# A change to a kernel

A Trainium2 kernel in Tile for eight cores. Each change is traced through the code before it is run; then its result is given, and at the end why.

## The inputs

From the reference program:

~~~python
kernel_name = 'mk_pixart_resid_d1_seqx_r8_bc4d80'
~~~

The reference program's inputs, by name, type and shape, before any split over the cores:

~~~text
x: bfloat16 [16, 128, 128]
ctx_1024: bfloat16 [16, 128, 128]
cond_1024: bfloat16 [16, 128]
L0_xcond_fusion_W: bfloat16 [128, 256]
L0_xcond_fusion_b: bfloat16 [128]
L0_xcond_ln_gamma: bfloat16 [128]
L0_xcond_ln_beta: bfloat16 [128]
L0_ffn_Wq: bfloat16 [128, 128]
L0_ffn_bq: bfloat16 [128]
L0_ffn_Wk: bfloat16 [128, 128]
L0_ffn_bk: bfloat16 [128]
L0_ffn_Wv: bfloat16 [128, 128]
L0_ffn_bv: bfloat16 [128]
L0_ffn_Wo: bfloat16 [128, 128]
L0_ffn_bo: bfloat16 [128]
L0_ffn_router_w: bfloat16 [128, 1]
L0_ffn_router_b: bfloat16 [1]
L0_ffn_W1: bfloat16 [4, 128, 512]
L0_ffn_b1: bfloat16 [4, 512]
L0_ffn_W2: bfloat16 [4, 512, 128]
L0_ffn_b2: bfloat16 [4, 128]
L0_ffn_ln1_g: bfloat16 [128]
L0_ffn_ln1_b: bfloat16 [128]
L0_ffn_ln2_g: bfloat16 [128]
L0_ffn_ln2_b: bfloat16 [128]
~~~

## The kernel

This version passes the check below.

~~~python
import numpy as np
import ml_dtypes
from concourse import mybir
ACT = mybir.ActivationFunctionType
OP = mybir.AluOpType
AX = mybir.AxisListType
BF = mybir.dt.bfloat16
F16 = mybir.dt.float16
F32 = mybir.dt.float32
I32 = mybir.dt.int32
P = 128
EPS = 1e-5
NB = 2
BIG = 1e30
_CORES = ("core_a", "core_b", "hbm")
def input_shard_spec():
    return {"x": (_CORES, None, None)}
R_COND, R_GAM, R_BET, R_FB, R_BV, R_BO, R_RW, R_G1, R_B1, R_B2 = 0, 4, 5, 6, 7, 8, 9, 10, 11, 12
NA, NBV = 6, 7
NV = NA + NBV
def _consts():
    eye = np.eye(P, dtype=np.float32)
    cen = eye - 1.0 / P
    return np.concatenate([eye, cen, -cen], 1).astype(np.float16)
def _consts2():
    t = np.zeros((P, 3 * P), np.float32)
    t[0, 0:P] = 1.0
    for c in range(2):
        t[c, P + c * P:P + (c + 1) * P] = 1.0
    return t.astype(np.float16)
def _masks():
    t = np.zeros((P, 4, P), np.float32)
    for e in range(4):
        t[e, e] = -BIG
    return t.reshape(P, 4 * P).astype(ml_dtypes.bfloat16)
def _chunksel():
    t = np.zeros((P, 4, P), np.float32)
    for c in range(4):
        t[32 + c, c] = 1.0
    return t.reshape(P, 4 * P).astype(ml_dtypes.bfloat16)
def _headmask():
    t = np.zeros((P, 4, P), np.float32)
    for p in range(P):
        t[p, (p % 64) // 16] = 1.0
    return t.reshape(P, 4 * P).astype(ml_dtypes.bfloat16)
def _consts32():
    t = np.zeros((P, 8), np.float32)
    t[:4, 4] = [0, 1, 2, 3]
    return t
HOPS = {"PA": 197, "PD": 197, "DP": 176, "AP": 163, "AD": 152, "DA": 152, "DD": 127, "AA": 127, "AG": 61, "DG": 68,
        "GD": 70, "GA": 70, "GP": 110, "PP": 0, "GG": 60, "PG": 150}
class Sched:
    def __init__(self):
        self.free = {}
        self.events = {}
        self.units = {}
        self.fill = lambda f, st, dur: None
    def start(self, s, eng):
        return max(s[0] + (HOPS.get(s[4] + eng, 110) if s[4] else 0), self.free.get(eng, 0))
    def pick(self, s):
        y = s[1]
        if y[0] == "X":
            return min(((e, d) for e, d in y[1]), key=lambda o: self.start(s, o[0]) + o[1])
        return (y[1], y[2]) if y[0] == "F" else y
    def run(self, gens, starts, prio):
        live = []
        for i, g in enumerate(gens):
            s = [starts[i], None, g, prio[i], None]
            if self.advance(s, None):
                live.append(s)
        while live:
            moved = False
            for s in list(live):
                y = s[1]
                if y[0] == "W" and y[1] in self.events:
                    s[0], s[4] = max(s[0], self.events[y[1]]), None
                    moved = True
                    if not self.advance(s, None):
                        live.remove(s)
            if moved:
                continue
            for s in sorted(live, key=lambda s: s[0] + s[3]):
                if s[1][0] == "Q" and self.units[s[1][1]]:
                    u = min(self.units[s[1][1]])
                    self.units[s[1][1]].remove(u)
                    if u[0] > s[0]:
                        s[0], s[4] = u[0], None
                    moved = True
                    if not self.advance(s, u[1]):
                        live.remove(s)
                    break
            if moved:
                continue
            ready = [s for s in live if s[1][0] not in "WQ"]
            s = min(ready, key=lambda s: self.start(s, self.pick(s)[0]) + s[3])
            eng, dur = self.pick(s)
            st = self.start(s, eng)
            if eng == "P":
                self.fill(self.free.get(eng, 0), st, dur)
            self.free[eng] = st + dur
            if s[1][0] != "F":
                s[0], s[4] = st + dur, eng
            if not self.advance(s, eng):
                live.remove(s)
    def advance(self, s, val):
        try:
            y = s[2].send(val)
            while y[0] in "SR":
                if y[0] == "S":
                    self.events[y[1]] = s[0] + 150
                else:
                    self.units[y[1]].append((s[0] + 150, y[2]))
                y = next(s[2])
            s[1] = y
            return True
        except StopIteration:
            return False
def kernel(tc, ins, outs):
    nc = tc.nc
    out = outs[0]
    V, S, PE, G = nc.vector, nc.scalar, nc.tensor, nc.gpsimd
    ctab = nc.inline_tensor(_consts(), "ctab")
    ctab2 = nc.inline_tensor(_consts2(), "ctab2")
    ctab32 = nc.inline_tensor(_consts32(), "ctab32")
    cmask = nc.inline_tensor(_masks(), "cmask")
    csel = nc.inline_tensor(_chunksel(), "csel")
    hsel = nc.inline_tensor(_headmask(), "hsel")
    with tc.sbuf_pool(name="w", bufs=1) as wp, tc.sbuf_pool(name="t", bufs=2) as tp, tc.psum_pool(name="ps", bufs=1) as pp:
        def bank(i, name):
            return pp.tile([P, 512], F32, name=name, tag=f"k{i}", bufs=1)
        dz = wp.tile([P, 512], F16, name="dz")
        V.memset(dz[:], 0.0)
        warm = [bank(6, "warm0"), 0]
        def dummy(n):
            if warm[0] is not None:
                PE.matmul(warm[0][:, 0:n], lhsT=dz[:, 0:P], rhs=dz[:, 0:n], start=True, stop=True)
        pe_busy = []
        def fill(f, st, dur):
            if st > 2300:
                w0 = st - 3400
                have = sum(min(e, st) - max(s, w0) for s, e in pe_busy if e > w0)
                for _ in range(max(0, min(int((1900 - have) / 62), int((st - f) * 0.65 / 62)))):
                    dummy(P)
                    pe_busy.append((f, f + 62))
                    f += 62
            pe_busy.append((st, st + dur))
        x_t = wp.tile([P, NB, P], BF, name="x_t")
        nc.sync.dma_start(out=x_t[:], in_=ins["x"].rearrange("b s h -> s b h"))
        cc = wp.tile([P, 3 * P], F16, name="cc")
        nc.scalar.dma_start(out=cc[:], in_=ctab[:])
        ident, cen, cneg = (cc[:, i * P:(i + 1) * P] for i in range(3))
        wctx = wp.tile([P, 4, P], BF, name="wctx")
        nc.sync.dma_start(out=wctx[:], in_=ins["ctx_1024"][0:4].rearrange("l h i -> h l i"))
        vA = wp.tile([NA, P], BF, name="vA")
        vB = wp.tile([NBV, P], BF, name="vB")
        def vload(eng, nm, t, r):
            src = ins[nm]
            src = src[:].unsqueeze(0) if len(src.shape) == 1 else src[:, :].rearrange("a b -> b a")
            eng.dma_start(out=t[r:r + 1, :], in_=src)
        nc.sync.dma_start(out=vA[0:4, :], in_=ins["cond_1024"][0:4, :])
        vload(nc.scalar, "L0_xcond_ln_gamma", vA, R_GAM)
        vload(nc.scalar, "L0_xcond_ln_beta", vA, R_BET)
        S.preload_act_table_set("sigmoid_and_others")
        for i, nm in enumerate(("L0_xcond_fusion_b", "L0_ffn_bv", "L0_ffn_bo", "L0_ffn_router_w", "L0_ffn_ln1_g", "L0_ffn_ln1_b", "L0_ffn_ln2_b")):
            if i >= 4:
                vload(nc.sync, nm, vB, i)
        cc2 = wp.tile([P, 3 * P], F16, name="cc2")
        nc.sync.dma_start(out=cc2[:], in_=ctab2[:])
        onesr, sel2 = cc2[:, 0:P], cc2[:, P:3 * P]
        fw = wp.tile([P, 2, P], BF, name="fw")
        nc.sync.dma_start(out=fw[:], in_=ins["L0_xcond_fusion_W"].rearrange("h (d i) -> h d i", d=2))
        wqkvo = wp.tile([P, 4, P], BF, name="wqkvo")
        for i, nm in ((3, "L0_ffn_Wo"), (0, "L0_ffn_Wq"), (1, "L0_ffn_Wk"), (2, "L0_ffn_Wv")):
            nc.sync.dma_start(out=wqkvo[:, i, :], in_=ins[nm][:, :])
        c32 = wp.tile([P, 8], F32, name="c32")
        nc.sync.dma_start(out=c32[:], in_=ctab32[:])
        qkb = wp.tile([P, 2, 8, 16], BF, name="qkb")
        V.memset(qkb[:], 0.0)
        V.memset(qkb[0:2, 1, :, 8:9], 1.0)
        nc.sync.dma_start(out=qkb[0:2, 0, :, 0:8], in_=ins["L0_ffn_bq"].rearrange("(g h d) -> g h d", g=2, h=8))
        nc.sync.dma_start(out=qkb[0:2, 1, :, 0:8], in_=ins["L0_ffn_bk"].rearrange("(g h d) -> g h d", g=2, h=8))
        hm = wp.tile([P, 4, P], BF, name="hm")
        nc.sync.dma_start(out=hm[:].rearrange("p h k -> p (h k)"), in_=hsel[:])
        rb = wp.tile([4, 1], BF, name="rb")
        nc.sync.dma_start(out=rb[:], in_=ins["L0_ffn_router_b"][:].unsqueeze(0).broadcast_to([4, 1]))
        b1m = wp.tile([P, 4, P], BF, name="b1m")
        nc.sync.dma_start(out=b1m[:].rearrange("p e f -> p (e f)"), in_=cmask[:])
        nc.sync.dma_start(out=b1m[32:36, :, :], in_=ins["L0_ffn_b1"].rearrange("e (c f) -> c e f", c=4))
        nmr = []
        for b in range(NB):
            t = wp.tile([P, 4, P], BF, name=f"nmr{b}")
            nc.sync.dma_start(out=t[:].rearrange("p e f -> p (e f)"), in_=csel[:])
            nmr.append(t)
        b2r = wp.tile([P, P], BF, name="b2r")
        G.memset(b2r[:], 0.0)
        nc.sync.dma_start(out=b2r[0:4, :], in_=ins["L0_ffn_b2"][:, :])
        g2b = wp.tile([P, P], BF, name="g2b")
        nc.sync.dma_start(out=g2b[:], in_=ins["L0_ffn_ln2_g"][:].unsqueeze(0).broadcast_to([P, P]))
        w1 = wp.tile([P, 4, 512], BF, name="w1")
        nc.sync.dma_start(out=w1[:], in_=ins["L0_ffn_W1"].rearrange("e i f -> i e f"))
        w2 = wp.tile([P, 4, 4, P], BF, name="w2")
        nc.sync.dma_start(out=w2[:], in_=ins["L0_ffn_W2"].rearrange("e (c f) h -> f e c h", c=4))
        mhalf = wp.tile([P, 2], F32, name="mhalf")
        G.memset(mhalf[:], -0.5)
        epsc = wp.tile([P, 1], F32, name="epsc")
        G.memset(epsc[:], EPS)
        rows = wp.tile([P, 3, P], F16, name="rows")
        G.memset(rows[:], 0.0)
        wpad = wp.tile([P, 2, 16, 16], BF, name="wpad")
        G.memset(wpad[:], 0.0)
        rb32 = wp.tile([4, 1], F32, name="rb32")
        nmx, va, mks = [], [], []
        for b in range(NB):
            mks.append(wp.tile([P, P], BF, name=f"mk{b}"))
            G.memset(mks[b][:], 0.0)
            nmx.append(wp.tile([P, 2, 8, 16], BF, name=f"nmx{b}"))
            G.memset(nmx[b][:], 0.0)
            va.append(wp.tile([P, 16, 9], BF, name=f"va{b}"))
            G.memset(va[b][:, :, 8:9], 1.0)
        msched = tc.manual_schedule(engines={mybir.EngineType.PE, mybir.EngineType.Activation, mybir.EngineType.DVE, mybir.EngineType.Pool})
        msched.__enter__()
        for _ in range(7):
            dummy(512)
        mvs = wp.tile([P, NB, 2], F32, name="mvs")
        vex = wp.tile([P, NB], F32, name="vex")
        rsx = wp.tile([P, NB], F32, name="rsx")
        xT = wp.tile([P, NB, P], F16, name="xT")
        xhT = wp.tile([P, NB, P], F16, name="xhT")
        wT = wp.tile([P, 4, P], BF, name="wT")
        vc = wp.tile([P, NV], F32, name="vc")
        vcb = wp.tile([P, NV], BF, name="vcb")
        nub = wp.tile([P, 4], F32, name="nub")
        gam = vc[:, R_GAM:R_GAM + 1]
        betb = vcb[:, R_BET:R_BET + 1]
        wg = wp.tile([P, 3, P], F16, name="wg")
        cg = wp.tile([P, P], F16, name="cg")
        ub = wp.tile([P, 4], F32, name="ub")
        cbr = wp.tile([P, P], F16, name="cbr")
        V.memset(cbr[:], 0.0)
        pw = bank(7, "pw")
        def xln(b):
            st = tp.tile([P, 6], F32, name=f"stx{b}")
            yield "D", 202
            V.bn_stats(out=st[:], in_=x_t[:, b, :])
            yield "D", 75
            V.bn_aggr(out=mvs[:, b, :], in_=st[:])
            yield "D", 69
            V.tensor_scalar(out=vex[:, b:b + 1], in0=mvs[:, b, 1:2], scalar1=EPS, scalar2=None, op0=OP.add)
            yield "G", 505
            G.tensor_tensor(out=rsx[:, b:b + 1], in0=vex[:, b:b + 1], in1=mhalf[:, 0:1], op=OP.pow)
            yield "S", f"xpow{b}"
            xh = tp.tile([P, P], F16, name=f"xh{b}")
            yield "D", 223
            V.tensor_scalar(out=xh[:], in0=x_t[:, b, :], scalar1=mvs[:, b, 0:1], scalar2=rsx[:, b:b + 1], op0=OP.subtract, op1=OP.mult)
            pt = bank(2 * b, f"pt{b}")
            yield "P", 110
            PE.matmul(pt[:, 0:P], lhsT=xh[:], rhs=ident, start=True, stop=True)
            yield "D", 198
            V.tensor_copy(out=xhT[:, b, :], in_=pt[:, 0:P])
            yield from layer0(b)
            yield "S", f"gates{b}"
        def prep_w0():
            yield "P", 440
            for l in range(4):
                PE.matmul(pw[:, l * P:(l + 1) * P], lhsT=wctx[:, l, :], rhs=ident, start=True, stop=True)
            yield "A", 158
            S.copy(out=wT[:, 0, :], in_=pw[:, 0:P])
            pv = bank(5, "pv")
            yield "P", 30
            PE.matmul(pv[:, 0:NA], lhsT=vA[:], rhs=ident[0:NA, 0:NA], start=True, stop=True)
            yield "D", 75
            V.tensor_copy(out=vc[:, 0:NA], in_=pv[:, 0:NA])
            yield "D", 69
            V.tensor_scalar(out=nub[:, 0:1], in0=vc[:, 0:1], scalar1=-1.0, scalar2=None, op0=OP.mult)
            yield "D", 69
            V.tensor_copy(out=vcb[:, 0:NA], in_=vc[:, 0:NA])
            yield from prep_gru()
        def prep_dma():
            yield "W", "xpow1"
            for i, nm in enumerate(("L0_xcond_fusion_b", "L0_ffn_bv", "L0_ffn_bo", "L0_ffn_router_w")):
                yield "G", 510
                vload(nc.gpsimd, nm, vB, i)
        def prep_vb():
            yield "W", "vb"
            yield "P", 30
            pv = bank(7, "pv2")
            PE.matmul(pv[:, 0:NBV], lhsT=vB[:], rhs=ident[0:NBV, 0:NBV], start=True, stop=True)
            yield "D", 75
            V.tensor_copy(out=vc[:, NA:NV], in_=pv[:, 0:NBV])
            yield "D", 69
            V.tensor_copy(out=vcb[:, NA:NV], in_=vc[:, NA:NV])
        def prep_gru():
            yield "A", 300
            S.copy(out=wT[:, 1:4, :], in_=pw[:, P:4 * P].rearrange("p (l h) -> p l h", l=3))
            yield "D", 160
            V.tensor_scalar(out=cg[:], in0=cen, scalar1=gam, scalar2=None, op0=OP.mult)
            yield "D", 230
            V.tensor_scalar(out=wg[:], in0=wT[:, 1:4, :], scalar1=gam, scalar2=None, op0=OP.mult)
            pb = bank(7, "pb")
            yield "P", 120
            for l in range(1, 4):
                PE.matmul(pb[:, l:l + 1], lhsT=wT[:, l, :], rhs=betb, start=True, stop=True)
            PE.matmul(pb[0:1, P:2 * P], lhsT=betb, rhs=cen, start=True, stop=True)
            yield "D", 70
            V.tensor_tensor(out=ub[:, 1:4], in0=pb[:, 1:4], in1=vc[:, 1:4], op=OP.add)
            yield "D", 70
            V.tensor_scalar(out=nub[:, 1:4], in0=ub[:, 1:4], scalar1=-1.0, scalar2=None, op0=OP.mult)
            yield "D", 200
            V.tensor_copy(out=cbr[0:1, :], in_=pb[0:1, P:2 * P])
            yield "S", "wgru"
        bankB = {}
        hcrF = {}
        def gates(b, d, l, pu, i):
            a = tp.tile([P, P], F32, name=f"a{b}{d}", tag=f"a{b}{d}")
            ac = tp.tile([P, P], F32, name=f"ac{b}{d}", tag=f"ac{b}{d}")
            th = tp.tile([P, P], F32, name=f"th{b}{d}", tag=f"th{b}{d}")
            nb_ = tp.tile([P, P], F32, name=f"nb{b}{d}", tag=f"nb{b}{d}")
            yield "A", 251
            S.activation(out=a[:], in_=pu, func=ACT.Sigmoid, bias=nub[:, l:l + 1], scale=-1.0)
            yield "F", "D", 135
            V.tensor_scalar(out=ac[:], in0=a[:], scalar1=1e-8, scalar2=None, op0=OP.max)
            yield "A", 251
            S.activation(out=th[:], in_=pu, func=ACT.Tanh, bias=ub[:, l:l + 1] if l else vc[:, 0:1], scale=1.0)
            yield "R", "u", i
            yield "D", 202
            V.scalar_tensor_tensor(out=nb_[:], in0=a[:], scalar=1.0, in1=th[:], op0=OP.subtract, op1=OP.mult)
            return ac, nb_
        def after(b, d, l, ac, nb_, hprev):
            g = 2 * b + d
            h = tp.tile([P, P], F16, name=f"h{b}{d}", tag=f"h{b}{d}")
            rv = slice(None, None, -1) if d else slice(None)
            pB = bankB[g]
            ft, tk = pB[:, 2 * P:3 * P], pB[:, 0:P]
            if l > 0:
                yield "F", "P", 264
                PE.matmul(ft, lhsT=cg[:], rhs=hprev[:], start=True, stop=False)
                PE.matmul(ft, lhsT=cbr[:], rhs=onesr, start=False, stop=False)
                PE.matmul(tk, lhsT=hprev[:], rhs=cg[:], start=False, stop=False)
                PE.matmul(tk, lhsT=onesr, rhs=cbr[:], start=False, stop=False)
            yield "D", 316
            V.tensor_tensor_scan(out=h[:, rv], data0=ac[:, rv], data1=nb_[:, rv], initial=0.0, op0=OP.mult, op1=OP.add)
            yield "P", 132
            PE.matmul(ft, lhsT=cneg, rhs=h[:], start=(l == 0), stop=False)
            PE.matmul(tk, lhsT=h[:], rhs=cneg, start=False, stop=True)
            jk = tp.tile([P, P + 1], BF, name=f"jk{b}{d}", tag=f"jk{b}{d}")
            ve = tp.tile([P, 1], F32, name=f"ve{b}{d}", tag=f"ve{b}{d}")
            r = tp.tile([P, 1], F16, name=f"r{b}{d}", tag=f"r{b}{d}")
            hs = tp.tile([P, P], F32, name=f"hs{b}{d}", tag=f"hs{b}{d}")
            yield "A", 251
            S.activation(out=jk[:], in_=pB[:, 0:P + 1], func=ACT.Square, scale=P ** -0.5, accum_out=ve[:])
            yield "F", "A", 158
            S.copy(out=hs[:], in_=ft)
            yield "G", 505
            G.tensor_tensor(out=r[:], in0=ve[:], in1=mhalf[:, 0:1], op=OP.pow)
            i = yield "Q", "u"
            yield "P", 66
            pu = bank(i, f"pr{b}{d}{l}")
            PE.matmul(pu[:, 0:P], lhsT=r[:, 0:1].broadcast_to([P, P]), rhs=ident, start=True, stop=True)
            hn = tp.tile([P, P], F16, name=f"hcr{b}{d}", tag=f"hcr{b}{d}")
            yield "D", 202
            V.tensor_tensor(out=hn[:], in0=pu[:, 0:P], in1=hs[:], op=OP.mult)
            if l == 3:
                yield "R", "u", i
                return hn
            if l == 0:
                yield "W", "wgru"
            yield "P", 66
            PE.matmul(pu[:, P:2 * P], lhsT=wg[:, l, :], rhs=hn[:], start=True, stop=True)
            return hn, pu[:, P:2 * P], i
        shared0 = {}
        def layer0(b):
            i = yield "Q", "u"
            yield "P", 66
            pu = bank(i, f"pu0{b}")
            PE.matmul(pu[:, 0:P], lhsT=wT[:, 0, :], rhs=xhT[:, b, :], start=True, stop=True)
            shared0[b] = yield from gates(b, 0, 0, pu[:, 0:P], i)
        def stream(b, d):
            g = 2 * b + d
            yield "W", f"gates{b}"
            if g not in bankB:
                bankB[g] = bank(g, f"pB{g}")
                V.memset(bankB[g][:, P:P + 1], float(np.sqrt(P * EPS)))
            hn, pu, i = yield from after(b, d, 0, *shared0[b], None)
            for l in range(1, 4):
                ac, nb_ = yield from gates(b, d, l, pu, i)
                if l == 3:
                    yield "S", f"tanh{g}"
                    hn = yield from after(b, d, l, ac, nb_, hn)
                else:
                    hn, pu, i = yield from after(b, d, l, ac, nb_, hn)
            hcrF[g] = hn
            yield "S", f"h{g}"
        fT = wp.tile([P, 2, P], BF, name="fT")
        fgt = wp.tile([P, 2, P], F16, name="fgt")
        fgc = wp.tile([P, 2, P], F16, name="fgc")
        fcol = wp.tile([P, 1], F16, name="fcol")
        woT = wp.tile([P, P], BF, name="woT")
        woc = wp.tile([P, P], F16, name="woc")
        def prep_late():
            pf = bank(7, "pf")
            yield "P", 352
            for d in range(2):
                PE.matmul(pf[:, d * P:(d + 1) * P], lhsT=fw[:, d, :], rhs=ident, start=True, stop=True)
                PE.matmul(pf[:, (2 + d) * P:(3 + d) * P], lhsT=fw[:, d, :], rhs=cen, start=True, stop=True)
            yield "A", 264
            S.copy(out=fT[:], in_=pf[:, 0:2 * P].rearrange("p (d h) -> p d h", d=2))
            yield "A", 358
            S.activation(out=fgc[:], in_=pf[:, 2 * P:4 * P].rearrange("p (d h) -> p d h", d=2), func=ACT.Copy, scale=gam)
            yield "D", 200
            V.tensor_scalar(out=fgt[:], in0=fT[:], scalar1=gam, scalar2=None, op0=OP.mult)
            pf2 = bank(7, "pf2")
            yield "P", 110
            PE.matmul(pf2[:, 0:P], lhsT=wqkvo[:, 3, :], rhs=ident, start=True, stop=True)
            for d in range(2):
                PE.matmul(pf2[:, P:P + 1], lhsT=fT[:, d, :], rhs=betb, start=(d == 0), stop=(d == 1))
            yield "D", 70
            V.tensor_tensor(out=fcol[:], in0=pf2[:, P:P + 1], in1=vc[:, R_FB:R_FB + 1], op=OP.add)
            yield "A", 158
            S.copy(out=woT[:], in_=pf2[:, 0:P])
            pr = bank(7, "pr")
            yield "P", 66
            PE.matmul(pr[:, 0:P], lhsT=woT[:], rhs=cen, start=True, stop=True)
            yield "A", 158
            S.copy(out=woc[:], in_=pr[:, 0:P])
            yield "P", 385
            PE.matmul(pr[0:1, P:2 * P], lhsT=fcol[:], rhs=cen, start=True, stop=True)
            PE.matmul(pr[0:1, 2 * P:3 * P], lhsT=fcol[:], rhs=ident, start=True, stop=False)
            PE.matmul(pr[0:1, 2 * P:3 * P], lhsT=vcb[:, R_B2:R_B2 + 1], rhs=ident, start=False, stop=True)
            PE.matmul(pr[0:1, 3 * P:4 * P], lhsT=vcb[:, R_BO:R_BO + 1], rhs=cen, start=True, stop=False)
            PE.matmul(pr[0:1, 3 * P:4 * P], lhsT=vcb[:, R_BV:R_BV + 1], rhs=woc[:], start=False, stop=True)
            yield "A", 400
            S.copy(out=rows[0:1].rearrange("p c h -> p (c h)"), in_=pr[0:1, P:4 * P])
            yield "S", "late"
        def prep_pool():
            for i in range(2):
                yield "G", 230
                G.tensor_copy(out=wpad[:, i, :, 0:8], in_=wqkvo[:, i, :].rearrange("p (h d) -> p h d", d=8))
            yield "W", "late"
            yield "G", 124
            G.tensor_copy(out=rb32[:], in_=rb[:])
        def xtrans(b):
            pt = bank(7, f"ptx{b}")
            yield "P", 66
            PE.matmul(pt[:, 0:P], lhsT=x_t[:, b, :], rhs=ident, start=True, stop=True)
            yield "A", 158
            S.copy(out=xT[:, b, :], in_=pt[:, 0:P])
        def chain(*gens):
            for g in gens:
                yield from g
        def exp_table():
            for g in range(4):
                yield "W", f"tanh{g}"
            yield "A", 1283
            S.preload_act_table_set("natural_log_exp_and_others")
            yield "S", "table"
        qps, kps, kms, qp2s, srcTs, x1bs, pos, p1s, x3s, hTs, pk2s = ({} for _ in range(11))
        ys = [wp.tile([P, P], BF, name=f"y{b}") for b in range(NB)]
        every = [wp.tile([P, 8, P], BF, name=f"every{b}") for b in range(NB)]
        sc = 8 ** -0.5
        def rsq(b, nm, var):
            l = tp.tile([P, 1], F32, name=f"l{nm}{b}")
            r = tp.tile([P, 1], F32, name=f"r{nm}{b}")
            yield "A", 188
            S.activation(out=l[:], in_=var, func=ACT.Ln, bias=epsc[:], scale=1.0)
            yield "A", 94
            S.activation(out=r[:], in_=l[:], func=ACT.Exp, scale=-0.5)
            return r
        def fuse(b):
            yield "W", "late"
            yield "W", f"h{2 * b}"
            yield "W", f"h{2 * b + 1}"
            h0, h1 = hcrF[2 * b], hcrF[2 * b + 1]
            p2 = bankB[2 * b]
            yield "P", 264
            PE.matmul(p2[:, 0:P], lhsT=xT[:, b, :], rhs=cen, start=True, stop=False)
            PE.matmul(p2[:, 0:P], lhsT=onesr, rhs=rows[:, 0, :], start=False, stop=False)
            PE.matmul(p2[:, 0:P], lhsT=h0[:], rhs=fgc[:, 0, :], start=False, stop=False)
            PE.matmul(p2[:, 0:P], lhsT=h1[:], rhs=fgc[:, 1, :], start=False, stop=True)
            jk = tp.tile([P, P + 1], BF, name=f"jkf{b}")
            ve = tp.tile([P, 1], F32, name=f"vef{b}")
            rf = tp.tile([P, 1], F32, name=f"rf{b}")
            s16 = tp.tile([P, P], F16, name=f"s16{b}")
            yield "A", 251
            S.activation(out=jk[:], in_=p2[:, 0:P + 1], func=ACT.Square, scale=P ** -0.5, accum_out=ve[:])
            yield "G", 505
            G.tensor_tensor(out=rf[:], in0=ve[:], in1=mhalf[:, 0:1], op=OP.pow)
            yield "D", 258
            V.tensor_scalar(out=s16[:], in0=p2[:, 0:P], scalar1=rf[:], scalar2=None, op0=OP.mult)
            yield "P", 66
            PE.matmul(p2[:, 2 * P:3 * P], lhsT=s16[:], rhs=ident, start=True, stop=True)
            srcT = tp.tile([P, P], F16, name=f"srcT{b}")
            yield "D", 198
            V.tensor_copy(out=srcT[:], in_=p2[:, 2 * P:3 * P])
            srcTs[b] = srcT
            yield "S", f"srcT{b}"
            i = yield "Q", "s"
            yield "P", 270
            pk2 = bank(i, f"pk2{b}")
            project(pk2, 1, srcT)
            kc = tp.tile([P, 2, P], BF, name=f"kc{b}")
            yield "A", 264
            S.copy(out=kc[:].rearrange("p g s -> p (g s)"), in_=pk2[:, 0:2 * P])
            yield "R", "s", i
            for g in range(2):
                km = kms[b, g] = tp.tile([P, 4, P], BF, name=f"km{b}{g}")
                yield "D", 327
                V.tensor_tensor(out=km[:], in0=kc[:, g].unsqueeze(1).broadcast_to([P, 4, P]), in1=hm[:], op=OP.mult)
                yield "S", f"km{b}{g}"
        def project(pj, i, srcT):
            PE.matmul(pj[:, 0:2 * P], lhsT=qkb[:, i].rearrange("p h d -> p (h d)"), rhs=sel2, start=True, stop=False)
            for g in range(2):
                PE.matmul(pj[:, g * P:(g + 1) * P], lhsT=wpad[:, i, 8 * g:8 * g + 8, :].rearrange("p h d -> p (h d)"),
                          rhs=srcT[:], start=False, stop=(g == 1))
        def queries(b):
            yield "W", f"srcT{b}"
            i = yield "Q", "s"
            yield "P", 270
            pq = bank(i, f"pq{b}")
            project(pq, 0, srcTs[b])
            qps[b] = tp.tile([P, 2, P], BF, name=f"qp{b}")
            qp2s[b] = tp.tile([P, 2, P], BF, name=f"qq{b}")
            yield "A", 264
            S.copy(out=qps[b][:].rearrange("p g s -> p (g s)"), in_=pq[:, 0:2 * P])
            yield "S", f"qp{b}"
            yield "R", "s", i
        def values(b):
            yield "W", f"qp{b}"
            h0, h1 = hcrF[2 * b], hcrF[2 * b + 1]
            i = yield "Q", "s"
            yield "P", 330
            p1 = bank(i, f"p1{b}")
            PE.matmul(p1[:, P:2 * P], lhsT=srcTs[b][:], rhs=wqkvo[:, 2, :], start=True, stop=True)
            PE.matmul(p1[:, 0:P], lhsT=xT[:, b, :], rhs=ident, start=True, stop=False)
            PE.matmul(p1[:, 0:P], lhsT=onesr, rhs=rows[:, 1, :], start=False, stop=False)
            PE.matmul(p1[:, 0:P], lhsT=h0[:], rhs=fgt[:, 0, :], start=False, stop=False)
            PE.matmul(p1[:, 0:P], lhsT=h1[:], rhs=fgt[:, 1, :], start=False, stop=True)
            x1bs[b] = tp.tile([P, P], F32, name=f"x1b{b}")
            yield "A", 158
            S.copy(out=va[b][:, :, 0:8], in_=p1[:, P:2 * P].rearrange("p (h d) -> p h d", d=8))
            yield "S", f"va{b}"
            yield "A", 158
            S.copy(out=x1bs[b][:], in_=p1[:, 0:P])
            yield "S", f"x1b{b}"
            yield "R", "s", i
        def attend(b, g):
            yield "W", f"qp{b}"
            yield "W", f"km{b}{g}"
            qp, km, qp2 = qps[b], kms[b, g], qp2s[b]
            ii = []
            for hf in range(2):
                i = yield "Q", "s"
                ii.append(i)
            yield "P", 400
            s1 = [bank(ii[hf], f"s1{b}{g}{hf}") for hf in range(2)]
            for hf in range(2):
                sl = slice(64 * hf, 64 * hf + 64)
                PE.matmul(s1[hf][:], lhsT=qp[sl, g, :], rhs=km[sl, :, :], start=True, stop=True)
            for hf in range(2):
                yield "D", 600
                V.tensor_reduce(out=nmx[b][:, g, 4 * hf:4 * hf + 4, 8], in_=s1[hf][:].rearrange("p (h k) -> p h k", k=P), axis=AX.X, op=OP.max, negate=True)
                yield "R", "s", ii[hf]
            i = yield "Q", "s"
            yield "P", 66
            ptm = bank(i, f"ptm{b}{g}")
            PE.matmul(ptm[:, 0:P], lhsT=nmx[b][:, g].rearrange("p h d -> p (h d)"), rhs=ident, start=True, stop=True)
            yield "D", 202
            V.tensor_tensor(out=qp2[:, g, :], in0=ptm[:, 0:P], in1=qp[:, g, :], op=OP.add)
            yield "R", "s", i
            yield "W", f"va{b}"
            yield "W", "table"
            ii = []
            for hf in range(2):
                i = yield "Q", "s"
                ii.append(i)
            yield "P", 420
            s2 = [bank(ii[hf], f"s2{b}{g}{hf}") for hf in range(2)]
            for h in range(4):
                for hf in range(2):
                    sl = slice(64 * hf, 64 * hf + 64)
                    PE.matmul(s2[hf][:, h * P:(h + 1) * P], lhsT=km[sl, h, :], rhs=qp2[sl, g, :], start=True, stop=True)
            for hf in range(2):
                pr = tp.tile([P, 512], F16, name=f"pr{b}{hf}")
                yield "A", 480
                S.activation(out=pr[:], in_=s2[hf][:], func=ACT.Exp, scale=sc)
                yield "R", "s", ii[hf]
                yield ("F" if hf == 0 else "P"), *(("P", 150) if hf == 0 else (150,))
                if b not in pos:
                    pos[b] = bank(2 * b, f"po{b}")
                    V.memset(pos[b][:, 3 * P:3 * P + 1], float(np.sqrt(P * EPS)))
                po = pos[b]
                for h in range(4):
                    hh = 8 * g + 4 * hf + h
                    PE.matmul(po[:, hh * 9:hh * 9 + 9], lhsT=pr[:, h * P:(h + 1) * P], rhs=va[b][:, hh, :], start=True, stop=True)
            yield "S", f"pv{b}{g}"
        def attn_out(b):
            yield "W", f"pv{b}0"
            yield "W", f"pv{b}1"
            yield "W", f"x1b{b}"
            p3 = pos[b]
            po3 = pos[b][:, 0:144].rearrange("p (h d) -> p h d", d=9)
            ri = tp.tile([P, 16, 1], F32, name=f"ri{b}")
            yield "D", 165
            V.reciprocal(out=ri[:], in_=po3[:, :, 8:9])
            at = tp.tile([P, P], F16, name=f"at{b}")
            yield "D", 202
            V.tensor_tensor(out=at[:].rearrange("p (h d) -> p h d", d=8), in0=po3[:, :, 0:8], in1=ri[:].broadcast_to([P, 16, 8]), op=OP.mult)
            yield "P", 66
            PE.matmul(p3[:, P:2 * P], lhsT=at[:], rhs=ident, start=True, stop=True)
            aT = tp.tile([P, P], F16, name=f"aT{b}")
            eng = yield "X", (("A", 158), ("D", 198))
            (S.copy if eng == "A" else V.tensor_copy)(out=aT[:], in_=p3[:, P:2 * P])
            yield "P", 198
            PE.matmul(p3[:, 2 * P:3 * P], lhsT=srcTs[b][:], rhs=ident, start=True, stop=False)
            PE.matmul(p3[:, 2 * P:3 * P], lhsT=onesr, rhs=rows[:, 2, :], start=False, stop=False)
            PE.matmul(p3[:, 2 * P:3 * P], lhsT=aT[:], rhs=woc[:], start=False, stop=True)
            jk = tp.tile([P, P + 1], BF, name=f"jg{b}")
            ve = tp.tile([P, 1], F32, name=f"vg{b}")
            r = tp.tile([P, 1], F32, name=f"rg{b}")
            yield "A", 251
            S.activation(out=jk[:], in_=p3[:, 2 * P:3 * P + 1], func=ACT.Square, scale=P ** -0.5, accum_out=ve[:])
            yield "G", 505
            G.tensor_tensor(out=r[:], in0=ve[:], in1=mhalf[:, 0:1], op=OP.pow)
            t16 = tp.tile([P, P], F16, name=f"t16{b}")
            yield "D", 258
            V.tensor_scalar(out=t16[:], in0=p3[:, 2 * P:3 * P], scalar1=r[:], scalar2=None, op0=OP.mult)
            yield "P", 66
            PE.matmul(p3[:, P:2 * P], lhsT=t16[:], rhs=ident, start=True, stop=True)
            x3 = tp.tile([P, P], F16, name=f"x3{b}")
            x3s[b] = x3
            yield "D", 319
            V.tensor_scalar(out=x3[:], in0=p3[:, P:2 * P], scalar1=vc[:, R_G1:R_G1 + 1], scalar2=vc[:, R_B1:R_B1 + 1], op0=OP.mult, op1=OP.add)
            yield "P", 66
            PE.matmul(p3[0:4, 0:P], lhsT=vcb[:, R_RW:R_RW + 1].broadcast_to([P, 4]), rhs=x3[:], start=True, stop=True)
            hTs[b] = tp.tile([P, 4, 4, P], BF, name=f"hT{b}")
            yield "S", f"x3{b}"
            pkk = p3[0:4, 0:P]
            ki = tp.tile([4, P], I32, name=f"ki{b}")
            yield "D", 258
            V.tensor_scalar(out=ki[:], in0=pkk, scalar1=rb32[:], scalar2=None, op0=OP.add)
            gt = tp.tile([4, P], F32, name=f"gt{b}")
            yield "D", 263
            V.scalar_tensor_tensor(out=gt[:], in0=pkk, scalar=rb32[:], in1=ki[:], op0=OP.add, op1=OP.is_lt)
            kf = tp.tile([4, P], I32, name=f"kf{b}")
            yield "D", 202
            V.tensor_tensor(out=kf[:], in0=ki[:], in1=gt[:], op=OP.subtract)
            ke = tp.tile([4, P], I32, name=f"ke{b}")
            yield "D", 135
            V.tensor_scalar(out=ke[:], in0=kf[:], scalar1=3, scalar2=None, op0=OP.bitwise_and)
            yield "D", 396
            V.tensor_scalar(out=nmr[b][0:4], in0=ke[:].unsqueeze(1).broadcast_to([4, 4, P]), scalar1=c32[0:4, 4:5], scalar2=None, op0=OP.not_equal)
            yield "S", f"nm{b}"
            yield "G", 257
            G.tensor_scalar(out=mks[b][0:4, :], in0=nmr[b][0:4, 0, :], scalar1=-1.0, scalar2=1.0, op0=OP.mult, op1=OP.add)
            yield "S", f"mk{b}"
        def expert(b, e):
            yield "W", f"x3{b}"
            if e > 0:
                yield "W", f"nm{b}"
            i = yield "Q", "s"
            yield "P", 264
            pe_ = bank(i, f"pe{b}{e}")
            for c in range(4):
                PE.matmul(pe_[:, c * P:(c + 1) * P], lhsT=w1[:, e, c * P:(c + 1) * P], rhs=x3s[b][:], start=(c == 0), stop=False)
            yield "W", f"nm{b}"
            yield "P", 263
            PE.matmul(pe_[:], lhsT=b1m[:, e, :], rhs=nmr[b][:].rearrange("p c s -> p (c s)"), start=False, stop=True)
            o = hTs[b][:, e].rearrange("p c s -> p (c s)")
            eng = yield "X", (("A", 478), ("D", 598))
            if eng == "A":
                S.activation(out=o, in_=pe_[:], func=ACT.Relu)
            else:
                V.tensor_scalar(out=o, in0=pe_[:], scalar1=0.0, scalar2=None, op0=OP.max)
            yield "R", "s", i
            yield "S", f"hT{b}{e}"
        def combine(b):
            yield "W", f"mk{b}"
            yield "P", 132
            pz = pos[b][:, 2 * P:3 * P]
            PE.matmul(pz, lhsT=mks[b][:], rhs=b2r[:], start=True, stop=False)
            PE.matmul(pz, lhsT=x3s[b][:], rhs=ident, start=False, stop=False)
            for e in range(4):
                yield "W", f"hT{b}{e}"
                yield "P", 264
                for c in range(4):
                    PE.matmul(pz, lhsT=hTs[b][:, e, c, :], rhs=w2[:, e, c, :], start=False, stop=(e == 3 and c == 3))
            st = tp.tile([P, 6], F32, name=f"st{b}")
            mv = tp.tile([P, 2], F32, name=f"mv{b}")
            yield "D", 198
            V.bn_stats(out=st[:], in_=pz)
            yield "D", 75
            V.bn_aggr(out=mv[:], in_=st[:])
            z1 = tp.tile([P, P], F32, name=f"z1{b}")
            yield "F", "D", 263
            V.scalar_tensor_tensor(out=z1[:], in0=pz, scalar=mv[:, 0:1], in1=g2b[:], op0=OP.subtract, op1=OP.mult)
            rs = yield from rsq(b, "z", mv[:, 1:2])
            yield "D", 263
            V.scalar_tensor_tensor(out=ys[b][:], in0=z1[:], scalar=rs[:], in1=x1bs[b][:], op0=OP.mult, op1=OP.add)
            yield "G", 1500
            with tc.collective(replica_groups=[list(range(8))], shared_outs=[every[b][:]], sems=1) as c:
                (recv,) = c.sems
                inc = c.remote_dma_broadcast_einops(every[b][:], ys[b][:], remote_sem=recv, repeat="R p f -> S p R f")
                c.wait_inc(recv, inc, acquire=[every[b][:]])
            nc.sync.dma_start(out=out.rearrange("(r b) s h -> b s r h", b=NB)[b], in_=every[b][:])
        sched = Sched()
        sched.fill = fill
        sched.units = {"u": [(0, 4), (0, 5)], "s": []}
        def lend(*events, units=(), us=0, to="s"):
            for e in events:
                yield "W", e
            for _ in range(us):
                i = yield "Q", "u"
                units = units + (i,)
            for i in units:
                yield "R", to, i
        def at(ev):
            yield "S", ev
        gens = [(at("vb"), 6100, 0), (xln(0), 0, 0), (xln(1), 0, 50), (prep_w0(), 1150, -100), (stream(0, 0), 0, 0), (stream(0, 1), 0, 0), (stream(1, 0), 0, 0), (stream(1, 1), 0, 0),
                (chain(xtrans(0), xtrans(1), prep_vb(), prep_late()), 4500, 100), (prep_pool(), 4500, 300), (prep_dma(), 0, 300),
                (lend("late", units=(7,), to="u"), 0, 0), (lend("h1", units=(1,)), 0, 0), (lend("h3", units=(3,)), 0, 0), (lend("h0", "h1", us=1), 0, 0), (lend("h2", "h3", us=2), 0, 0), (exp_table(), 0, 400)]
        for b in range(NB):
            pb = 0
            gens += [(fuse(b), 0, pb), (queries(b), 0, pb), (values(b), 0, pb + 30), (attend(b, 0), 0, pb), (attend(b, 1), 0, pb + 20),
                     (attn_out(b), 0, pb - 200)] + [(expert(b, e), 0, pb + 5 * e) for e in range(4)] + [(combine(b), 0, pb - 100)]
        sched.run(*zip(*gens))
        msched.__exit__(None, None, None)
~~~

## The check

Each version is built for the chip and then run in the instruction-level simulator with its race detector on. The run must end, and the outputs must be finite and agree with the reference within bounds. A version can fail by a data race, a semaphore race, a deadlock, NaN or inf, wrong values, a read of memory that it has not written, or a refusal by the build. The simulator fills memory that was never written with NaN and refuses most reads of bytes that still belong to an earlier tile. Tile gives a tile its slot at its first write; tiles of one tag take their slots in the order in which the code first writes them, while other ready work may be reordered; a deadlock over slots is found when the kernel is built.

## Change 1, to the kernel above

~~~diff
--- before.py
+++ after.py
@@ -272,6 +272,7 @@
             V.tensor_copy(out=vc[:, 0:NA], in_=pv[:, 0:NA])
             yield "D", 69
             V.tensor_scalar(out=nub[:, 0:1], in0=vc[:, 0:1], scalar1=-1.0, scalar2=None, op0=OP.mult)
+            yield "S", "w0"
             yield "D", 69
             V.tensor_copy(out=vcb[:, 0:NA], in_=vc[:, 0:NA])
             yield from prep_gru()
@@ -369,6 +370,7 @@
             return hn, pu[:, P:2 * P], i
         shared0 = {}
         def layer0(b):
+            yield "W", "w0"
             i = yield "Q", "u"
             yield "P", 66
             pu = bank(i, f"pu0{b}")
@@ -435,9 +437,11 @@
             for i in range(2):
                 yield "G", 230
                 G.tensor_copy(out=wpad[:, i, :, 0:8], in_=wqkvo[:, i, :].rearrange("p (h d) -> p h d", d=8))
+            yield "S", "wpad"
             yield "W", "late"
             yield "G", 124
             G.tensor_copy(out=rb32[:], in_=rb[:])
+            yield "S", "rb"
         def xtrans(b):
             pt = bank(7, f"ptx{b}")
             yield "P", 66
@@ -466,6 +470,7 @@
             S.activation(out=r[:], in_=l[:], func=ACT.Exp, scale=-0.5)
             return r
         def fuse(b):
+            yield "W", "wpad"
             yield "W", "late"
             yield "W", f"h{2 * b}"
             yield "W", f"h{2 * b + 1}"
@@ -629,6 +634,7 @@
             x3s[b] = x3
             yield "D", 319
             V.tensor_scalar(out=x3[:], in0=p3[:, P:2 * P], scalar1=vc[:, R_G1:R_G1 + 1], scalar2=vc[:, R_B1:R_B1 + 1], op0=OP.mult, op1=OP.add)
+            yield "W", "rb"
             yield "P", 66
             PE.matmul(p3[0:4, 0:P], lhsT=vcb[:, R_RW:R_RW + 1].broadcast_to([P, 4]), rhs=x3[:], start=True, stop=True)
             hTs[b] = tp.tile([P, 4, 4, P], BF, name=f"hT{b}")
@@ -721,5 +727,10 @@
             pb = 0
             gens += [(fuse(b), 0, pb), (queries(b), 0, pb), (values(b), 0, pb + 30), (attend(b, 0), 0, pb), (attend(b, 1), 0, pb + 20),
                      (attn_out(b), 0, pb - 200)] + [(expert(b, e), 0, pb + 5 * e) for e in range(4)] + [(combine(b), 0, pb - 100)]
-        sched.run(*zip(*gens))
+        prio = (
+                -429, 25, 38, 31, 0, -60, 53, 4, 109, 1500, -150, 142, 539,
+                -1500, 527, -626, 1267, 24, -149, 324, 2, 33, -125, -175, -165, -380,
+                -87, -47, 6, 13, -231, 43, -6, -252, 409, 298, 470, 474, 1095,
+        )
+        sched.run([g for g, _, _ in gens], [t for _, t, _ in gens], prio)
         msched.__exit__(None, None, None)
~~~

### Trace

1. The diff, hunk by hunk.
 - `prep_w0`: adds event `w0` after the `nub[:, 0:1]` write.
 - `layer0`: adds a wait on `w0` before it takes a "u" unit (PSUM bank 4 or 5).
 - `prep_pool`: adds events `wpad` (after both `wpad` copies) and `rb` (after `rb32`).
 - `fuse`: waits on `wpad`.
 - `attn_out`: waits on `rb` between the `x3` write and the router matmul.
 - The last hunk replaces the 39 priorities. The diff changes no tile, shape or instruction line. These events belong to the Python `Sched` class and are not chip semaphores; they change the order in which instructions are written.

2. Does the tuple match `gens`? The list holds 17 + 2·11 = 39 generators and the tuple holds 3·13 = 39 values. `prep_w0` gets 31, `xln` 25 and 38, the streams 0, -60, 53, 4, the chain 109, `prep_pool` 1500, `prep_dma` -150 and `exp_table` 1267. The lengths agree.

3. Can a new event be awaited and never set? `w0` comes from `prep_w0`, which waits on nothing before it. `wpad` follows two "G" steps with no wait. `rb` needs `late`, which the chain sets after `vb`; `vb` is set at once by `at("vb")`. None of these needs `layer0`, `fuse` or `attn_out`. Priority 1500 delays `prep_pool` but cannot starve it, because the others run out of ready steps. No cycle.

4. Do the new priorities let a read be written before its producer? The early schedule, by hand with `HOPS`: `xln(0)` pow on G is 743-1248 and `xln(1)` pow 1248-1753, so `xpow1` is 1903. `prep_w0` matmuls run 1150-1590, the wT copy 1787-1945, `pv` 2108, its copy 2335, `nub` 2727-2796, so `w0` is 2946. Both `layer0` matmuls follow, at 2946 and 3012. They read `wT[:, 0, :]`, and the gates read `nub[:, 0:1]` and `vc[:, 0:1]`, all written earlier.

5. Bank 5 serves both `pv` and unit 5. `pv` is read at 2335, before `w0`; unit 5 is taken only after it. Closed by `yield "W", "w0"`.

6. The `vB` rows from `prep_dma`: G steps at 1903, 2473, 3043, 3613. `prep_vb` can start only at 6250 (6100 + 150), key 6359. All four loads are written well before the read of `vB`.

7. Bank 7 is shared by `prep_w0`/`prep_gru` (`pw`, `pb`) and the chain (`ptx0`, `ptx1`, `pv2`, ...) with no event between them. Does the new order close a loop over the slot? Continuing: `wT[:, 1:4]` is copied from `pw` at 3144; `cg` is at 3596, `wg` at 3982, and the `pb` matmuls at 4388-4508. The chain's `ptx0` has start 4508, key 4617. The `ub` read of `pb` has key at least 4736. So `ptx0` is written on the PE queue before either DVE read of `pb`, and must wait for `pb` to be released.

8. What lies ahead of those reads on DVE? In order after `ptx0`: `nb_` of `xln(1)` (key 4638), the scan of stream (0,1) (4742), (0,0) (5118), (1,1) (5438), then `ub` (5781), the scan of (1,0) (5873), `nub` (6167), and the `cbr` copy (6364), plus the memsets of banks 2 and 3; those of banks 0 and 1 come before `ptx0`. The scans take `shared0` tiles, whose Sigmoid and Tanh were written before `ptx0`. The memsets of banks 0 and 2 need only DVE's own earlier `pt` copies; banks 1 and 3 are fresh. None reads a matmul issued after `ptx0`.

9. What lies on the other queues? On PE behind `ptx0` come `ptx1`, three of the streams' `cneg` matmul pairs, and `pv2` (key 6359, just before `cbr`). On Act, the `xT` copy (key 4880), the second `xT` copy and the Square steps wait for PE, but no DVE step up to `cbr` needs them. G's pow steps there feed PE only later. So DVE drains, `pb` is released, and PE continues: a stall, not a cycle. First writes in bank 7 run `pw`, `pb`, `ptx0`, `ptx1`, `pv2`, consistent with all these queues. `pw`'s last reader (3144) precedes `pb`.

10. Do the streams outrun a two-slot tag? `ac{b}0` and `nb{b}0` from `layer0` are read by both streams of one b. The third tile of that tag appears in layer 2 of stream (b,0). All four layer-0 scans are written by key 5873, before any stream passes `wgru`. Closed.

11. `wgru` gates every use of `wg`, `cg`, `cbr`, `ub[:, 1:4]` and `nub[:, 1:4]`, since layer 0 of each stream waits on it before leaving `after`.

12. Units: each "R" follows the last read of its bank (Tanh in `gates`, Exp in `attend`, Relu in `expert`), so no later tile is written before the earlier reads. Streams hold one unit and release it before asking again; the `lend` that takes one "u" unit first waits for `h0` and `h1`, the one that takes two for `h2` and `h3`, and `late` adds unit 7, so `lend` with priorities 527 or -626 cannot stop them. "s" ends with banks 1, 3, 4, 5, 7: five units. Four `attend` generators holding one each leave a fifth, so one gets its pair. `expert` 0 holds a unit while awaiting `nm`, but `attn_out` takes no unit.

13. Banks 0 and 2 go `pt`, `pB`, `po`, ordered by `gates`, `srcT`/`qp` and `pv`. The Trainium skill says a `first_mm` matmul clears bits over the whole bank in its quadrants. In `combine` the group in `pz` opens after `mk`, and the router matmul of that bank was written before `x3` and `nm`. No clear falls inside the group.

14. Tables: `exp_table` waits for all four `tanh` events, and Exp in `attend` waits on `table`; the Ln in `combine` comes after that. Priority 1267 only delays it.

15. `wpad` in `project` and `rb32` in `attn_out` are each read after the event that follows their write. `rows`, `fgt`, `fgc` and `woc` are under `late`. The collectives keep one order on every core, since every core runs the one order that `Sched` writes.

16. Weighing: the riskiest new order is `ptx0` ahead of the `pb` reads in bank 7. It closes because `V.tensor_copy(out=cbr[0:1, :], ...)` and everything ahead of it on DVE need no later matmul. No fault remains. The new events guard the flows that the priorities could have broken, so a pass is forecast.

Verdict before the run: it passes the check (chance of passing: 88 in 100).

### Result

The version passed the check.

## Why change 1 passed

A near version read memory that it had not written, or went out of bounds:

~~~text
concourse.bass_interp.WorkerFailure: Worker process crashed during simulation: 1 (exit code 1), 2 (exit code 1), 3 (exit code 1), 4 (exit code 1), 5 (exit code 1), 6 (exit code 1), 7 (exit code 1), 8 (exit code 1)
Worker 1 raised RuntimeError: Attempt to read data for sbuf tensor nub_195 (id: 45) accessed memory that's uninitialized
(The other workers' errors are in this exception's `raised`, and on stderr.)
~~~

From that version to this one:

~~~diff
--- before.py
+++ after.py
@@ -273,4 +273,5 @@
             yield "D", 69
             V.tensor_scalar(out=nub[:, 0:1], in0=vc[:, 0:1], scalar1=-1.0, scalar2=None, op0=OP.mult)
+            yield "S", "w0"
             yield "D", 69
             V.tensor_copy(out=vcb[:, 0:NA], in_=vc[:, 0:NA])
@@ -370,4 +371,5 @@
         shared0 = {}
         def layer0(b):
+            yield "W", "w0"
             i = yield "Q", "u"
             yield "P", 66
@@ -436,7 +438,9 @@
                 yield "G", 230
                 G.tensor_copy(out=wpad[:, i, :, 0:8], in_=wqkvo[:, i, :].rearrange("p (h d) -> p h d", d=8))
+            yield "S", "wpad"
             yield "W", "late"
             yield "G", 124
             G.tensor_copy(out=rb32[:], in_=rb[:])
+            yield "S", "rb"
         def xtrans(b):
             pt = bank(7, f"ptx{b}")
@@ -467,4 +471,5 @@
             return r
         def fuse(b):
+            yield "W", "wpad"
             yield "W", "late"
             yield "W", f"h{2 * b}"
@@ -630,4 +635,5 @@
             yield "D", 319
             V.tensor_scalar(out=x3[:], in0=p3[:, P:2 * P], scalar1=vc[:, R_G1:R_G1 + 1], scalar2=vc[:, R_B1:R_B1 + 1], op0=OP.mult, op1=OP.add)
+            yield "W", "rb"
             yield "P", 66
             PE.matmul(p3[0:4, 0:P], lhsT=vcb[:, R_RW:R_RW + 1].broadcast_to([P, 4]), rhs=x3[:], start=True, stop=True)
@@ -723,7 +729,7 @@
                      (attn_out(b), 0, pb - 200)] + [(expert(b, e), 0, pb + 5 * e) for e in range(4)] + [(combine(b), 0, pb - 100)]
         prio = (
-                1500, -233, -38, -103, -2, -10, 12, 70, 117, 127, 387, 1237, 124,
-                -1001, 300, 120, 873, -131, 393, 9, -79, 68, -270, -125, -165, -874,
-                -16, -164, 20, -208, -48, -13, 145, -324, 16, 123, 526, 585, 644,
+                -429, 25, 38, 31, 0, -60, 53, 4, 109, 1500, -150, 142, 539,
+                -1500, 527, -626, 1267, 24, -149, 324, 2, 33, -125, -175, -165, -380,
+                -87, -47, 6, 13, -231, 43, -6, -252, 409, 298, 470, 474, 1095,
         )
         sched.run([g for g, _, _ in gens], [t for _, t, _ in gens], prio)
~~~

The easiest break is the first Sigmoid: `bias=nub[:, l:l + 1]` with l = 0 reads a column that `prep_w0` writes in another generator. `Sched` decides the order in which instructions are written, and a read written before its producer finds unwritten memory if nothing has written those bytes before. The rule comes from the code and the message.

The near version had neither `yield "S", "w0"` nor `yield "W", "w0"`, and died with "accessed memory that's uninitialized" on `nub_195`. The message does not name the column, but the code does: columns 1 to 3 are written before `wgru` and read only after it, in that version too, so the unwritten column is column 0. By hand, its priorities (-233 for `xln(0)`, -103 for `prep_w0`) put the Sigmoid at key 2353 and the `nub` write no earlier than 2434.

The new tuple alone would not have cured it. Without the wait, `xln(0)` at 25 brings the Sigmoid to key 2708, while DVE, busy to 2727 with the second `xhT` copy, gives `nub` key 2758 (not run). With the wait, `layer0` starts at 2946, after `nub` is written. In the passing kernel the old priorities (-100 for `prep_w0`, 0 for `xln(0)`) kept the order: by hand, `nub` has key 2437 and the Sigmoid 2683.

On a chip. No chip run of this version is shown, and a pass in the simulator leaves that open.

The trace in hindsight. The forecast was right. Step 4 decided it: it closes the `nub[:, 0:1]` and `wT[:, 0, :]` reads through `w0` at 2946. The recounted times agree, including `pb` at 4388-4508, `ptx0` at key 4617, `ub` at 5781, `cbr` at 6364 and `pv2` at 6359. The pass settles the doubt of steps 7 to 9: `ptx0` written ahead of the `pb` reads is not a slot deadlock at build. It also settles the unit and slot counts of steps 10 and 12 for this tuple. Step 16 ranked bank 7 as riskiest, while the near version's run shows that the `nub` order was the one that had broken.

To carry over. When priorities of a generator scheduler that writes the program are changed, check that every tile passed between generators has an event set after its write and awaited before its read, or count by hand that its write still comes first, because an order that held only through the old priorities can flip.
